# A change to a kernel

A Trainium2 kernel in raw Bass. Each change is traced through the code before it is run; then its result is given, and at the end why.

## The inputs

From the reference program:

~~~python
kernel_name = 'mk_conv_seq_d2_conv_nchw512_101b3e'
~~~

The reference program's inputs, by name, type and shape:

~~~text
x: float32 [8, 512, 32, 32]
L0_conv_gn_w: float32 [512]
L0_conv_gn_b: float32 [512]
L0_conv_qkv_w: float32 [1536, 512]
L0_conv_qkv_b: float32 [1536]
L0_conv_proj_w: float32 [512, 512]
L0_conv_proj_b: float32 [512]
L1_conv_wq: float32 [512, 512]
L1_conv_wk: float32 [512, 512]
L1_conv_wv: float32 [512, 512]
L1_conv_wo: float32 [512, 512]
L1_conv_ln_w: float32 [512]
L1_conv_ln_b: float32 [512]
~~~

## The kernel

This version passes the check below. Parts that the changes do not touch are left out, as marked.

~~~python
from contextlib import ExitStack
from dataclasses import dataclass
import numpy as np
import concourse.bass as bass
from concourse import mybir
ALU = mybir.AluOpType
ACT = mybir.ActivationFunctionType
F32 = mybir.dt.float32
F32R = mybir.dt.float32r
AX_X = mybir.AxisListType.X
P = 128
HALF = 512
BATCH, C, N = 8, 512, 1024
CT = C // P
NT = N // P
HEADS, HD = 8, 64
# ... lines 17 to 40 left out
def parts_by_step():
    at = {}
# ... lines 43 to 76 left out
W_SLOTS = 2
# ... lines 78 to 92 left out
def bank_events():
    events, at, last = [], 0, {}
# ... lines 95 to 138 left out
def attention_layer(nc, x, w_pieces, bias_half, bias_v, bias_o, gn_wb, x1, consts):
    ident, gmat, s_const = consts
    ctx, places = ExitStack(), ExitStack()
    def sb(name, shape, dt=F32):
        return places.enter_context(nc.sbuf_tensor(name, shape, dt))
# ... lines 144 to 147 left out
    xs = sb("x_tiles", [P, CT, N])
# ... lines 149 to 171 left out
    carry = sb("carry", [P, 1])
# ... lines 173 to 230 left out
    def tensor(pe, then):
# ... lines 232 to 250 left out
        def project(u, parts):
# ... lines 252 to 254 left out
            slot = m % W_SLOTS
            high, low = (oh, ol) if u[0] == "o" else (hh, hl)
            if 0 in parts:
# ... lines 258 to 260 left out
                else:
                    pe.wait_ge(s_w[slot], 32 * (m // W_SLOTS))
# ... lines 263 to 301 left out
        def take_first_max(i, n):
# ... lines 303 to 310 left out
            mm(ring[:, i % 2, n * HALF:(n + 1) * HALF], q1[:, 0, first:first + HALF - 3:4],
               k1[:, 0, n * HALF:(n + 1) * HALF], start=True, stop=True).then_inc(s_max, 1)
# ... lines 313 to 323 left out
        def scores(h, s):
# ... lines 325 to 327 left out
            else:
                pe.wait_ge(s_mx, 2 * (NT - AHEAD))
# ... lines 330 to 397 left out
        def last_output(t, out):
            m = PIECES.index(("o", BATCH - 1, t))
            slot = m % W_SLOTS
            pe.wait_ge(s_w[slot], 32 * (m // W_SLOTS))
# ... lines 402 to 412 left out
    def scalar(act, then):
        def split_high(w):
            raw, high, _ = place(w)
# ... lines 416 to 420 left out
        def exps(t):
            r = t % 2
            act.wait_ge(s_sc, t + 1)
            if t > 1:
                act.wait_ge(s_phu, t - 1)
            nc.scalar.activation(ph[:, r, :], ring[:, r, :], ACT.Exp, scale=ATT_SCALE).then_inc(s_ph, 1)
            if t > 1:
                act.wait_ge(s_pl, t - 1)
            nc.scalar.activation(p32[:, r, :], ring[:, r, :], ACT.Exp, scale=ATT_SCALE).then_inc(s_p32, 1)
# ... lines 430 to 435 left out
        def numer_denom(t):
# ... lines 437 to 440 left out
            nc.scalar.activation(nd[:, h % 2, i * HALF:(i + 1) * HALF], pv[:, :], ACT.Copy).then_inc(s_nd, 1)
# ... lines 442 to 467 left out
        def normed_full(b, t):
            act.wait_ge(s_gab, b + 1)
            a, c = gs[:, 6, t:t + 1], gs[:, 7, t:t + 1]
            nc.scalar.activation(xs[:, t, :], xs[:, t, :], ACT.Identity, bias=c, scale=a).then_inc(s_h32, 1)
        def normed_high(b, t):
# ... lines 473 to 478 left out
            nc.scalar.activation(hh[:, t, :], xs[:, t, :], ACT.Copy).then_inc(s_hh, 1)
# ... lines 480 to 524 left out
    def vector(dve, then):
        stt, tt = nc.vector.scalar_tensor_tensor, nc.vector.tensor_tensor
        def split_low(w):
            raw, high, low = place(w)
            dve.wait_ge(s_rawh, w + 1)
            tt(low, raw, high.bitcast(F32), ALU.subtract).then_inc(s_rawl, 1)
# ... lines 531 to 541 left out
        def top_of_halves(h, i):
            blocks = slice(4 * i, 4 * i + 4)
            dve.wait_ge(s_mx, (h * NT + 4 * i + 4) * 2)
# ... lines 545 to 580 left out
        def last_residual(t, out):
            dve.wait_ge(s_unit, unit(("o", BATCH - 1, t, 1)))
            dve.wait_ge(s_xin[t], xin(("r", BATCH - 1)))
            stt(out=xs[:, t, :], in0=out, scalar=bo[:, t:t + 1], in1=xs[:, t, :],
                op0=ALU.add, op1=ALU.add).then_inc(s_x1, 2)
        def residual(u):
            _, b, t, i = u
# ... lines 588 to 623 left out
        def tile_stats(b, t):
# ... lines 625 to 627 left out
            for i in range(2):
                nc.vector.bn_stats(bst[:, i, :], xs[:, t, i * HALF:(i + 1) * HALF]).then_inc(s_bn, 1)
# ... lines 630 to 632 left out
        def normed_low(b, t):
            dve.wait_ge(s_hh, bt((b, t)))
            tt(hl[:, t, :], xs[:, t, :], hh[:, t, :].bitcast(F32), ALU.subtract).then_inc(s_hl, 1)
# ... lines 636 to 643 left out
        def step(h, s):
# ... lines 645 to 660 left out
            if b < BATCH:
# ... lines 662 to 710 left out
        then(dve, lambda: o_low(ALL_PAIRS - 1), last_residual)
    def gpsimd(pool, then):
        def normalise(h):
            a = h % 2
            rows = slice(a * HD, (a + 1) * HD)
            pool.wait_ge(s_rb[a], 16 * (h // 2 + 1))
            pool.wait_ge(s_nd, 2 * h + 2)
            if a == 1:
                pool.wait_ge(s_rstd, min((h + 3) // HEADS + 1, BATCH))
            nc.gpsimd.tensor_tensor(on[rows, :], nd[rows, a, :], on[rows, :], ALU.mult).then_inc(s_on, 1)
# ... lines 721 to 733 left out
        for h in range(1, ALL_HEADS):
            b = h // HEADS + 1
            if h % HEADS == 5 and b < BATCH:
# ... lines 737 to 740 left out
    def sync(sp, early, then, raw4):
# ... lines 742 to 748 left out
        def store_split(w):
            _, high, low = place(w)
# ... lines 751 to 753 left out
            sp.dma_start(to[1], low.bitcast(F32)).then_inc(s_split[place_use(w)[0]], 16)
        def load_piece(m):
            slot = m % W_SLOTS
# ... lines 757 to 763 left out
            sp.dma_start(wh[:, slot, :].bitcast(F32), src[0]).then_inc(s_w[slot], 16)
            sp.dma_start(wl[:, slot, :].bitcast(F32), src[1]).then_inc(s_w[slot], 16)
        def twins(u):
            kind, n, i = u
            cols = slice(i * HALF, (i + 1) * HALF)
# ... lines 769 to 773 left out
        def max_to_row(h, i):
            sp.wait_ge(s_mtop, 2 * h + i + 1)
            row = q2[HD:HD + 1, q_slot(h), i * HALF:(i + 1) * HALF].bitcast(F32)
# ... lines 777 to 790 left out
        def rec_to_rows(h):
# ... lines 792 to 795 left out
            sp.dma_start(on[a * HD:(a + 1) * HD, :], rrow[a:a + 1, :].broadcast_to([HD, N])).then_inc(s_rb[a], 16)
        def load_x(b, t):
# ... lines 798 to 800 left out
            elif b > 1:
                sp.wait_ge(s_xout[t], xout(b - 2))
            sp.dma_start(xs[:, t, :], x[b, t * P:(t + 1) * P, :]).then_inc(s_xin[t], 16)
        def load_residual(b, t):
            if b + 1 < BATCH:
# ... lines 806 to 808 left out
            sp.dma_start(xs[:, t, :], x[b, t * P:(t + 1) * P, :]).then_inc(s_xin[t], 16)
        def store(b, t):
            sp.wait_ge(s_x1, oo(("o", b, t, 1)))
            sp.dma_start(x1[b, t * P:(t + 1) * P, :], xs[:, t, :]).then_inc(s_xout[t], 16)
        def after_store(b, t):
            if b + 2 < BATCH:
                load_x(b + 2, t)
        def step(h, s):
# ... lines 817 to 853 left out
            if h == ALL_HEADS - 3 and s == 0:
                for i in range(2):
                    for c in (2 * i, 2 * i + 1):
                        sp.wait_ge(s_xout[c], xout(BATCH - 2))
                    sp.dma_start(raw2[:, i, :, :], raw4[i]).then_inc(s_raw2, 16)
            if h % HEADS == 6 and s == 2 and h // HEADS + 1 < BATCH:
# ... lines 860 to 883 left out
        for t in range(CT):
            load_residual(BATCH - 1, t)
        rec_to_row(ALL_HEADS - 1)
        then(sp, lambda: rec_to_rows(ALL_HEADS - 1),
             lambda t: load_piece(PIECES.index(("o", BATCH - 1, t)) + W_SLOTS), lambda t: store(BATCH - 1, t))
    def tokens_before(b, c):
        return s_xout[c], xout(b)
    FIRST.append(FirstLayer(
        ctx, dict(tensor=tensor, scalar=scalar, vector=vector, gpsimd=gpsimd, sync=sync),
        dict(tiles=tiles, wv_p=wv_p, wo_p=wo_p),
        dict(s_sc=s_sc, s_p32=s_p32, s_pl=s_pl, s_plu=s_plu, s_mx=s_mx, s_nd=s_nd, s_kql=s_kql, s_vl=s_vl, s_ol=s_ol,
             s_oh=s_oh, s_on=s_on, s_x1=s_x1, s_unit=s_unit, s_mrow=s_mrow, s_raw2l=s_raw2l, s_raw2h=s_raw2h,
             stored=tokens_before, residual_done=lambda t: oo(("o", BATCH - 1, t, 1)),
# ... lines 897 to 899 left out
TOP = 256
RT = TOP // P
LN_EPS = 1e-5
TOP_SCALE = C ** -0.5
CLIP = 80.0
FINITE = 3.4028234663852886e38
def batch(b):
    return b if 0 <= b < BATCH else None
# ... lines 908 to 926 stand in the diff
SLOTS1 = 4
HELD = dict(t=3, w=3, rows=7, q=4, k=4, s=3, x=3)
def tile_slots():
    until, holder, slot, last = [1, 2, 3, 0], [None] * SLOTS1, {}, {}
    for n, u in enumerate(UNITS1):
        i = until.index(min(until))
        slot[u], last[u] = i, holder[i]
        until[i], holder[i] = n + HELD.get(u[0], 2), u
    return slot, last
SLOT1, HOLDER1 = tile_slots()
def top_layer(nc, x1, y, raw4, ln_wb, shapes_only, ident):
    first = FIRST.pop()
    mem, told = first.shared, first.signals
    with first.ctx as ctx:
        def sb(name, shape, dt=F32):
            return ctx.enter_context(nc.sbuf_tensor(name, shape, dt))
# ... lines 943 to 948 left out
        changed = [sb(f"x_changed{i}", [P, RT, C]) for i in range(2)]
        ys, xr = sb("y_tiles", [P, 2, N]), sb("x1_again", [P, 2, N])
        wq, wk = (sb(n, [P, 2, CT, C], F32R) for n in ("wq_parts", "wk_parts"))
        x1_tiles, ww = [], []
        for i in range(2):
            x1_tiles.append(sb(f"x1_full{i}", [P, 2, N]))
            ww.append(sb(f"w_part{i}", [P, CT, C], F32R))
        x1f = [x1_tiles[i][:, j, :] for i in range(2) for j in range(2)]
        sel, flags = sb("chosen", [P, NT, TOP], F32R), sb("flags", [P, N])
        xsp, lnb = sb("x_chosen_parts", [P, 2, CT, TOP], F32R), sb("ln_weight_bias", [P, 2, C])
        back, xrow = [], []
        for i in range(2):
            back.append(sb(f"x_back{i}", [P, NT // 2, C]))
            xrow.append(sb(f"x_rows_part{i}", [P, RT, C], F32R))
        q_t, k_t = (sb(n, [P, 2, CT, TOP], F32R) for n in ("q_turned_parts", "k_turned_parts"))
        a_t = whole(q_t[:, :, :, :])[:, 0:2 * RT * TOP].rearrange("p (a j r) -> p a j r", a=2, j=RT)
        tok = sb("token_rows", [P, 2, N])
        junk = flags[:, :].bitcast(BF16).rearrange("p (i x) -> p i x", i=2)
        qkn = sb("q_k_normed", [P, 2, RT, C])
        raw_row = whole(qkn[:, :, :, :])
        qn, kn = qkn[:, 0, :, :], qkn[:, 1, :, :]
        ex, sc = (flat(kn)[:, i * RT * TOP:(i + 1) * RT * TOP].rearrange("p (r c) -> p r c", r=RT) for i in range(2))
        fin = flat(qn)[:, 0:RT * TOP].bitcast(U32).rearrange("p (r c) -> p r c", r=RT)
        xsel = sb("x_chosen", [P, RT, C])
        xh = sb("x_high", [P, CT, N], F32R)
        with nc.sbuf_tensor("x_back_full", [P, CT, N], F32) as xf:
            pass
        xl = sb("x_low", [P, CT, N], F32R)
        ranks, lower = sb("rank_numbers", [P, TOP]), sb("lower_tokens", [P, P])
        equal = sb("equal_flags", [P, P])[:, :].bitcast(BF16).rearrange("p (i x) -> p i x", i=2)
# ... lines 979 to 990 stand in the diff
        d_imp, d_cnt, d_sel, d_id, d_lo, d_ln, d_sm, d_set, d_row, d_y = (
            sem(n) for n in ("d_imp", "d_cnt", "d_sel", "d_id", "d_lo", "d_ln", "d_sm", "d_set", "d_row", "d_y"))
        p_pow, p_xl = sem("p_pow"), sem("p_xl")
        a_w, d_w, s_wr, a_wqk, p_wqk, s_lnb = (
            sem(n) for n in ("a_w", "d_w", "s_wr", "a_wqk", "p_wqk", "s_lnb"))
        s_gath = [sem(f"s_gath{r}") for r in range(RT)]
        s_scat = [sem(f"s_scat{r}") for r in range(RT)]
        s_tokd = [sem(f"s_tokd{i}") for i in range(2)]
        s_back = [sem(f"s_back{i}") for i in range(2)]
# ... lines 1000 to 1002 left out
        ALL = range(BATCH)
        unit = Count([u for u in UNITS1 if u[0] != "o"])
        hi = lo = Count([u for u in UNITS1 if u[0] in SPLIT1])
        im = Count([(k, b) for b in ALL for k in ("probe", "zero", "guard")])
        cn = Count([(k, b) for b in ALL for k in [("c", t) for t in range(NT)] + ["s1", "s2"]])
# ... lines 1008 to 1010 left out
        sf = Count([(k, b) for b in ALL for k in ("scale", "probe", "zero", "guard", "clip", "max", "neg", "recip",
                                                   "norm0", "norm1")])
        def slot(u):
            return ring[:, SLOT1[u], :]
        def second_tensor(pe, last_output):
            mm, tr = nc.tensor.matmul, nc.tensor.transpose
            def free(u):
                w = HOLDER1[u]
                if w is None:
                    if SLOT1[u] < 2:
                        pe.wait_ge(told["s_p32"], TILES)
                    elif SLOT1[u] == 2:
                        pe.wait_ge(told["s_mx"], 2 * NT * ALL_HEADS)
# ... lines 1024 to 1027 left out
                else:
                    b = w[-1]
                    if w[0] == "t":
                        pe.wait_ge(a_sq, NT * b + 2 * w[1] + 2)
                    elif w[0] == "w":
                        pe.wait_ge(d_w, w[1] + 1)
                    elif w[0] == "o":
                        pe.wait_ge(told["s_x1"], told["residual_done"](w[1]))
                    elif w[0] == "rows":
                        pe.wait_ge(d_cnt, cn((("c", NT - 1), b)))
                    elif w[0] == "id":
                        pe.wait_ge(d_id, ids((1, b)))
                    elif w[0] == "x":
                        pe.wait_ge(a_xh, CT * b + w[1] + 1)
                    elif w[0] == "e":
                        pe.wait_ge(d_y, CT * b + w[1] + 1)
                    elif w[0] == "u":
                        pe.wait_ge(a_z, b + 1)
                    elif w[0] in ("q", "k"):
                        pe.wait_ge(d_ln, ln((w[0], "w1", b)))
                    elif w[0] == "s":
# ... lines 1049 to 1051 left out
                return slot(u)
            def to_tokens(u):
                _, i, b = u
# ... lines 1055 to 1058 left out
                for a in range(2):
                    for c in range(CT):
                        n = 2 * i + a
                        done = tr(out[:, a * C + c * P:a * C + (c + 1) * P], x1f[c][:, n * P:(n + 1) * P], ident[:, :])
                done.then_inc(s_unit, 1)
            def turn_back(u):
                _, c, b = u
                out = free(u)
                for n in range(NT):
                    if c == 0 and n % (NT // 2) == 0:
                        pe.wait_ge(s_back[n // (NT // 2)], 16 * (b + 1))
                    done = tr(out[:, n * P:(n + 1) * P], back[n // (NT // 2)][:, n % (NT // 2), c * P:(c + 1) * P],
                              ident[:, :])
                done.then_inc(s_unit, 1)
            def output(u):
                _, t, b = u
# ... lines 1075 to 1077 left out
                for c in range(CT):
# ... lines 1079 to 1081 left out
                    for i, (a, w) in enumerate(((0, xh), (0, xl), (1, xh))):
                        for n in range(2):
                            done = mm(out[:, n * HALF:(n + 1) * HALF], ww[a][:, c, t * P:(t + 1) * P],
                                      w[:, c, n * HALF:(n + 1) * HALF], start=(c == 0 and i == 0),
                                      stop=(c == CT - 1 and i == 2))
                done.then_inc(s_unit, 1)
            def spread_importance(u):
                out = free(u)
                pe.wait_ge(d_imp, im(("guard", u[1])))
                for t in range(NT):
                    done = tr(out[:, t * P:(t + 1) * P], imp[:, 1, t:t + 1].broadcast_to([P, P]), ident[:, :])
                done.then_inc(s_unit, 1)
            def chosen_numbers(u):
# ... lines 1095 to 1097 left out
                for t in range(NT):
                    done = mm(out[:, 0:TOP], numb[:, t:t + 1].broadcast_to([P, P]), sel[:, t, :],
                              start=(t == 0), stop=(t == NT - 1))
                done.then_inc(s_unit, 1)
            def to_channels(u, src):
                out = free(u)
                for c in range(CT):
                    for r in range(RT):
# ... lines 1106 to 1108 left out
            def product(u):
# ... lines 1110 to 1113 left out
                for i in range(2):
                    c = 2 * u[1] + i
                    for m in range(CT):
                        for n, (x, y) in enumerate(((0, 0), (0, 1), (1, 0))):
                            done = mm(out[:, i * HALF:(i + 1) * HALF], wv[:, x, m, c * P:(c + 1) * P], wo[:, y, m, :],
                                      start=(m == 0 and n == 0), stop=(m == CT - 1 and n == 2))
                done.then_inc(s_unit, 1)
            def project(u, w):
                out = free(u)
                pe.wait_ge(d_lo, lo(("xs", u[1])))
                for r in range(RT):
                    for c in range(CT):
                        l = [xsp[:, a, c, r * P:(r + 1) * P] for a in range(2)]
                        for i, (a, v) in enumerate(((0, 0), (0, 1), (1, 0))):
                            done = mm(out[:, r * C:(r + 1) * C], l[a], w(v, c), start=(c == 0 and i == 0),
                                      stop=(c == CT - 1 and i == 2))
                done.then_inc(s_unit, 1)
            def top_scores(u):
                out = free(u)
                pe.wait_ge(d_lo, lo(("qt", u[1])))
                pe.wait_ge(d_lo, lo(("kt", u[1])))
                for r in range(RT):
                    for c in range(CT):
                        for i, (a, v) in enumerate(((0, 0), (0, 1), (1, 0))):
                            done = mm(out[:, r * HALF:r * HALF + TOP], q_t[:, a, c, r * P:(r + 1) * P],
                                      k_t[:, v, c, :], start=(c == 0 and i == 0), stop=(c == CT - 1 and i == 2))
                done.then_inc(s_unit, 1)
            def turn_weights(u):
                out = free(u)
                pe.wait_ge(d_sm, sf(("norm1", u[1])))
                for j in range(RT):
                    for r in range(RT):
# ... lines 1146 to 1148 left out
            def change(u):
# ... lines 1150 to 1152 left out
                pe.wait_ge(d_lo, lo(("at", u[1])))
                for r in range(RT):
                    for j in range(RT):
                        for i, (a, v) in enumerate(((0, 0), (0, 1), (1, 0))):
                            done = mm(out[:, r * C:(r + 1) * C], a_t[:, a, j, r * P:(r + 1) * P], xrow[v][:, j, :],
                                      start=(j == 0 and i == 0), stop=(j == RT - 1 and i == 2))
                done.then_inc(s_unit, 1)
            for i in ROUNDS:
                for u in round_order(i):
# ... lines 1162 to 1164 left out
                    elif kind == "e":
                        output(u)
                    elif kind == "rows":
                        spread_importance(u)
                    elif kind == "id":
                        chosen_numbers(u)
                    elif kind == "x":
                        turn_back(u)
                    elif kind == "xs":
                        for r in range(RT):
                            pe.wait_ge(s_gath[r], 16 * (b + 1))
                        to_channels(u, xsel)
                    elif kind == "w":
                        product(u)
                    elif kind == "o":
                        last_output(u[1], free(u))
                    elif kind == "q":
# ... lines 1182 to 1184 left out
                    elif kind == "k":
# ... lines 1186 to 1188 left out
                    elif kind == "qt":
                        pe.wait_ge(d_ln, ln(("q", "b1", b)))
                        to_channels(u, qn)
                    elif kind == "kt":
                        pe.wait_ge(d_ln, ln(("k", "b1", b)))
                        to_channels(u, kn)
                    elif kind == "s":
                        top_scores(u)
                    elif kind == "at":
# ... lines 1198 to 1200 left out
        def second_scalar(act, last_o_high):
            act_ = nc.scalar.activation
            high_of = dict(xs=flat(xsp[:, 0, :, :]), qt=flat(q_t[:, 0, :, :]), kt=flat(k_t[:, 0, :, :]),
                           at=flat(a_t[:, 0, :, :]))
            def tokens(u):
                _, i, b = u
# ... lines 1207 to 1212 left out
                act_(tok[:, i % 2, :], slot(u), ACT.Copy).then_inc(a_tok, 1)
                for a in range(2):
                    if a == 0:
                        act.wait_ge(a_tok, m + 1)
                    if i == 0 and a == 0 and b > 0:
                        act.wait_ge(d_imp, im(("guard", b - 1)))
                    act_(slot(u)[:, a * C:(a + 1) * C], slot(u)[:, a * C:(a + 1) * C], ACT.Square,
                         accum_out=imp[:, 0, 2 * i + a:2 * i + a + 1]).then_inc(a_sq, 1)
            def turned_back(u):
                _, c, b = u
# ... lines 1223 to 1225 left out
                act_(xf[:, c, :], slot(u), ACT.Copy).then_inc(a_xf, 1)
                act_(xh[:, c, :], slot(u), ACT.Copy).then_inc(a_xh, 1)
            def rows_high(b):
                for r in range(RT):
                    act.wait_ge(s_gath[r], 16 * (b + 1))
                if b > 0:
                    act.wait_ge(s_unit, unit(("u", b - 1)))
                act_(flat(xrow[0][:, :, :]), flat(xsel[:, :, :]), ACT.Copy).then_inc(a_row, 1)
            def weighed(u):
                b = u[1]
                act.wait_ge(s_unit, unit(u))
                if b > 1:
                    for r in range(RT):
                        act.wait_ge(s_scat[r], 16 * (b - 1))
                act_(flat(changed[b % 2][:, :, :]), slot(u), ACT.Copy).then_inc(a_z, 1)
            def high(u):
                to = high_of[u[0]]
                act.wait_ge(s_unit, unit(u))
                act_(to, slot(u)[:, 0:to.shape[1]], ACT.Copy).then_inc(a_hi, 1)
            def exps(b):
                act.wait_ge(d_sm, sf(("neg", b)))
                for r in range(RT):
                    act_(ex[:, r, :], sc[:, r, :], ACT.Exp, bias=sm[:, 0, r:r + 1],
                         accum_out=sm[:, 1, r:r + 1]).then_inc(a_ex, 1)
            def product_high(j):
                act.wait_ge(s_unit, unit(("w", j, 0)))
                act_(ww_row[0][:, j * N:(j + 1) * N], slot(("w", j, 0)), ACT.Copy).then_inc(a_w, 1)
            def weights_high(i):
# ... lines 1254 to 1262 stand in the diff
                        product_high(u[1])
                        if u[1] == 0:
                            last_o_high()
                        else:
                            weights_high(0)
                            weights_high(1)
                    elif u[0] == "x":
                        turned_back(u)
                    elif u[0] == "u":
                        weighed(u)
                    elif u[0] in SPLIT1:
# ... lines 1274 to 1281 stand in the diff
                           qt=[flat(q_t[:, i, :, :]) for i in range(2)], kt=[flat(k_t[:, i, :, :]) for i in range(2)],
                           at=[flat(a_t[:, i, :, :]) for i in range(2)])
            def guard(b):
                dve.wait_ge(a_sq, NT * (b + 1))
                v.tensor_scalar(impf[:, :], imp[:, 0, :], 0.0, 0.0, ALU.mult, ALU.is_equal).then_inc(d_imp, 1)
                v.memset(imp[:, 1, :], 0.0).then_inc(d_imp, 1)
                dve.wait_ge(d_imp, im(("zero", b)))
                v.memset(carry[:, :], 0.0)
                v.copy_predicated(imp[:, 1, :], impf[:, :], imp[:, 0, :]).then_inc(d_imp, 1)
            def count(b, t):
                src = slot(("rows", b))
                if t == 0:
                    dve.wait_ge(s_unit, unit(("rows", b)))
                mine = imp[:, 1, t:t + 1]
                ones = junk[:, t % 2, :]
                if t > 1:
                    dve.wait_ge(d_cnt, cn((("c", t - 2), b)))
                if t > 0:
                    v.tensor_scalar(ones[:, 0:t * P], src[:, 0:t * P], mine, 0.0, ALU.is_ge, ALU.add,
                                    accum_out=cnt[:, 0, t:t + 1])
                v.tensor_scalar(ones[:, t * P:N], src[:, t * P:N], mine, 0.0, ALU.is_gt, ALU.add,
                                accum_out=cnt[:, 1, t:t + 1])
                v.scalar_tensor_tensor(out=equal[:, t % 2, :], in0=src[:, t * P:(t + 1) * P], scalar=mine,
                                       in1=lower[:, :], op0=ALU.is_equal, op1=ALU.mult,
                                       accum_out=cnt[:, 2, t:t + 1]).then_inc(d_cnt, 1)
            def choose(b):
                dve.wait_ge(d_cnt, cn((("c", NT - 1), b)))
                v.tensor_tensor(cnt[:, 3, :], cnt[:, 0, :], cnt[:, 1, :], ALU.add).then_inc(d_cnt, 1)
                dve.wait_ge(d_cnt, cn(("s1", b)))
                v.tensor_tensor(cnt[:, 4, :], cnt[:, 2, :], cnt[:, 3, :], ALU.add).then_inc(d_cnt, 1)
                dve.wait_ge(d_cnt, cn(("s2", b)))
                if b > 0:
                    dve.wait_ge(s_unit, unit(("id", b - 1)))
                for t in range(NT):
                    done = v.tensor_scalar(sel[:, t, :], ranks[:, :], cnt[:, 4, t:t + 1], None, ALU.is_equal)
                done.then_inc(d_sel, 1)
            def numbers(b):
                src = slot(("id", b))
                dve.wait_ge(s_unit, unit(("id", b)))
                for r in range(RT):
                    v.scalar_tensor_tensor(out=junk[:, r, 0:P], in0=src[:, r * P:(r + 1) * P], scalar=1.0,
# ... lines 1323 to 1332 stand in the diff
                                ALU.subtract).then_inc(d_row, 1)
            def y_tile(t, b):
                u, m = ("e", t, b), CT * b + t
                dve.wait_ge(s_unit, unit(u))
                dve.wait_ge(s_again[t % 2], 16 * (2 * b + t // 2 + 1))
                if m > 1:
                    dve.wait_ge(s_out[m % 2], 16 * (m // 2))
                else:
                    for c in range(CT):
                        dve.wait_ge(*told["stored"](BATCH - 1, c))
                v.tensor_tensor(ys[:, m % 2, :], slot(u), xr[:, t % 2, :], ALU.add).then_inc(d_y, 1)
            def low(u):
                to = part_of[u[0]]
                dve.wait_ge(a_hi, hi(u))
                v.tensor_tensor(to[1], slot(u)[:, 0:to[0].shape[1]], to[0].bitcast(F32), ALU.subtract
                                ).then_inc(d_lo, 1)
            def layer_norm(w, b):
                src, to = slot((w, b)), qn if w == "q" else kn
                dve.wait_ge(s_unit, unit((w, b)))
                for r in range(RT):
                    v.bn_stats(st[:, r, :], src[:, r * C:(r + 1) * C]).then_inc(d_ln, 1)
                    dve.wait_ge(d_ln, ln((w, f"s{r}", b)))
                    v.memset(carry[:, :], 0.0)
# ... lines 1356 to 1359 left out
                for r in range(RT):
                    v.scalar_tensor_tensor(out=to[:, r, :], in0=src[:, r * C:(r + 1) * C], scalar=mv[:, r, 0:1],
# ... lines 1362 to 1365 left out
            def softmax_in(b):
                src = slot(("s", b)).rearrange("p (r c) -> p r c", r=RT)[:, :, 0:TOP]
# ... lines 1368 to 1374 left out
                v.memset(carry[:, :], 0.0)
                v.copy_predicated(sc[:, :, :], fin[:, :, :], ex[:, :, :]).then_inc(d_sm, 1)
                step("guard")
# ... lines 1378 to 1382 left out
            def softmax_out(b):
                step = lambda k: dve.wait_ge(d_sm, sf((k, b)))
                dve.wait_ge(a_ex, RT * (b + 1))
                v.reciprocal(sm[:, 2, :], sm[:, 1, :]).then_inc(d_sm, 1)
                step("recip")
                for r in range(RT):
# ... lines 1389 to 1394 left out
            v.tensor_scalar(flags[:, 0:P], lower[:, :], 1.0, 0.0, ALU.mult, ALU.add,
                            accum_out=idf[:, 0:1]).then_inc(d_set, 1)
            dve.wait_ge(d_set, 3)
            for t in range(NT):
                done = v.tensor_scalar(numb[:, t:t + 1], idf[:, 0:1], float(t * P), None, ALU.add)
            done.then_inc(d_set, 1)
            def product_low(j):
                src = slot(("w", j, 0))
                dve.wait_ge(s_unit, unit(("w", j, 0)))
                dve.wait_ge(a_w, j + 1)
                v.tensor_tensor(ww_row[1][:, j * N:(j + 1) * N], src, ww_row[0][:, j * N:(j + 1) * N].bitcast(F32),
# ... lines 1406 to 1408 left out
            guard(0)
            for t in range(2):
                count(0, t)
            product_low(1)
            for t in range(2, NT):
# ... lines 1414 to 1466 stand in the diff
                nc.gpsimd.tensor_tensor(rs[:, 1, :], rs[:, 0, :], rs[:, 2, :], ALU.pow).then_inc(p_pow, 1)
            def gather(b):
                pool.wait_ge(d_id, ids(("whole", b)))
                for j in range(2):
                    pool.wait_ge(s_tokd[j], 16 * 2 * (b + 1))
                if b > 0:
                    pool.wait_ge(s_unit, unit(("xs", b - 1)))
                    pool.wait_ge(d_row, b)
                else:
# ... lines 1476 to 1490 stand in the diff
                    pool.wait_ge(a_xf, CT * b + c + 1)
                    pool.wait_ge(a_xh, CT * b + c + 1)
                    nc.gpsimd.tensor_tensor(xl[:, c, :], xf[:, c, :], xh[:, c, :].bitcast(F32),
                                            ALU.subtract).then_inc(p_xl, 1)
            def weights_low(i):
                row = (wq_row, wk_row)[i]
                pool.wait_ge(a_wqk, i + 1)
                nc.gpsimd.tensor_tensor(row[:, CT * C:2 * CT * C], raw_row, row[:, 0:CT * C].bitcast(F32),
                                        ALU.subtract).then_inc(p_wqk, 1)
            pool.wait_ge(d_set, 2)
            weights_low(0)
# ... lines 1502 to 1511 stand in the diff
                if b is not None:
                    scatter(b)
        def load(sp, b):
            for c in range(CT):
                if b > 0:
                    sp.wait_ge(s_unit, unit(("t", CT - 1, b - 1)))
                else:
                    sp.wait_ge(told["s_sc"], (ALL_HEADS - 2) * STEPS)
                sp.wait_ge(*told["stored"](b, c))
                sp.dma_start(x1f[c], x1[b, c * P:(c + 1) * P, :]).then_inc(s_in[c], 16)
        def second_sync_early(sp):
            load(sp, 0)
# ... lines 1524 to 1526 left out
        def second_sync(sp, last_reciprocals, last_piece, last_store):
            def load_again(b, c):
# ... lines 1529 to 1531 left out
                else:
                    sp.wait_ge(*told["stored"](BATCH - 1, 2 + n))
                sp.dma_start(xr[:, c % 2, :], x1[b, c * P:(c + 1) * P, :]).then_inc(s_again[c % 2], 16)
            def load_back(b):
                for r in range(RT):
                    sp.wait_ge(s_scat[r], 16 * (b + 1))
# ... lines 1538 to 1551 stand in the diff
                sp.wait_ge(d_y, m + 1)
                sp.dma_start(y[b, t * P:(t + 1) * P, :], ys[:, m % 2, :]).then_inc(s_out[m % 2], 16)
            def load_weights(i):
                if i == 0:
                    sp.wait_ge(told["s_on"], ALL_HEADS)
# ... lines 1557 to 1561 left out
            sp.dma_start(lnb[:, 0, :], ln_wb[0:1, :].broadcast_to([P, C])).then_inc(s_lnb, 16)
            sp.dma_start(lnb[:, 1, :], ln_wb[1:2, :].broadcast_to([P, C])).then_inc(s_lnb, 16)
            store_tokens(0, 0)
            store_tokens(0, 1)
            load_weights(0)
            store_tokens(0, 2)
            store_tokens(0, 3)
            load(sp, 1)
            last_piece(0)
            load_weights(1)
            last_piece(1)
            for t in range(CT - 1):
                last_store(t)
# ... lines 1575 to 1605 stand in the diff
        @block.tensor
        def _(pe):
            first.programs["tensor"](pe, second_tensor)
        @block.scalar
        def _(act):
            first.programs["scalar"](act, second_scalar)
        @block.vector
        def _(dve):
            first.programs["vector"](dve, second_vector)
        @block.gpsimd
        def _(pool):
            first.programs["gpsimd"](pool, second_gpsimd)
        @block.sync
        def _(sp):
            first.programs["sync"](sp, second_sync_early, second_sync, raw4)
def make_constants(nc, ctx):
# ... lines 1622 to 1624 left out
    with nc.Block() as block:
        @block.gpsimd
        def _(pool):
# ... lines 1628 to 1646 left out
def kernel(**inputs):
# ... lines 1648 to 1652 left out
    order = np.arange(P)
    arrays = dict(
        x=np.ascontiguousarray(a["x"].reshape(BATCH, C, N)),
        pieces=np.concatenate([_pieces(a["L0_conv_qkv_w"][2 * C:]), _pieces(a["L0_conv_qkv_w"][:2 * C]),
                               _pieces(a["L0_conv_proj_w"])]),
        bias_half=np.ascontiguousarray(qkv_b.reshape(3 * HEADS, HD).T),
        bias_v=columns(qkv_b[2 * C:]),
# ... lines 1660 to 1664 left out
        shapes=np.concatenate([np.tile(np.arange(TOP), (P, 1)), order[None, :] < order[:, None]],
# ... lines 1666 to 1668 left out
    ap = {name: nc.dram_tensor(f"in_{name}", v.shape, F32, kind="ExternalInput").ap() for name, v in arrays.items()}
    out = nc.dram_tensor("out", [BATCH, C, N], F32, kind="ExternalOutput").ap()
    x1 = nc.dram_tensor("x1", [BATCH, C, N], F32).ap()
# ... lines 1672 to 1678 left out
~~~

## The check

Each version is built for the chip and then run in the instruction-level simulator with its race detector on. The run must end, and the outputs must be finite and agree with the reference within bounds. A version can fail by a data race, a semaphore race, a deadlock, NaN or inf, wrong values, a read of memory that it has not written, or a refusal by the build. The simulator fills memory that was never written with NaN and refuses most reads of bytes that still belong to an earlier tile.

## Change 1, to the kernel above

~~~diff
--- before.py
+++ after.py
@@ -908,19 +908,19 @@
 def batches_of(i):
     return [batch(b) for b in (i + 2, i + 1, i, i - 1, i - 2)]
 BF16, U32 = mybir.dt.bfloat16, mybir.dt.uint32
-ROUNDS = range(-1, BATCH + 2)
+ROUNDS = range(-2, BATCH + 2)
 def round_order(i):
     t, a, b, c, d = batches_of(i)
-    if i < 0:
-        order = [("t", 0, a), ("t", 1, a), ("w", 0, a), ("t", 2, a), ("t", 3, a), ("w", 1, a), ("rows", a), ("o", 0, a),
-                 ("o", 1, a), ("id", a), ("t", 0, t), ("t", 1, t), ("o", 2, a), ("t", 2, t), ("t", 3, t), ("xs", a)]
-    elif i == 0:
-        order = [("rows", a), ("q", b), ("k", b), ("qt", b), ("o", 3, b), ("kt", b), ("s", b), ("t", 0, t), ("t", 1, t),
-                 ("id", a), ("at", b), ("t", 2, t), ("t", 3, t), ("xs", a), ("u", b)]
+    if i == -2:
+        order = [("t", 0, t), ("t", 1, t), ("w", 0, t), ("t", 2, t), ("t", 3, t), ("w", 1, t), ("rows", t), ("o", 0, t),
+                 ("o", 1, t), ("id", t)]
+    elif i == -1:
+        order = [("t", 0, t), ("t", 1, t), ("o", 2, a), ("t", 2, t), ("t", 3, t), ("xs", a), ("rows", t), ("o", 3, a)]
     else:
-        order = [("rows", a), ("q", b), ("k", b), ("e", 0, d), ("qt", b), ("e", 1, d), ("kt", b), ("e", 2, d), ("id", a),
-                 ("s", b), ("t", 0, t), ("t", 1, t), ("e", 3, d), ("at", b), ("t", 2, t), ("t", 3, t), ("x", 0, c),
-                 ("x", 1, c), ("x", 2, c), ("x", 3, c), ("xs", a), ("u", b)]
+        order = [("t", 0, t), ("t", 1, t), ("q", b), ("t", 2, t), ("t", 3, t), ("k", b), ("e", 0, d)]
+        order += [("id", a)] if i == 0 else []
+        order += [("rows", t), ("xs", a), ("qt", b), ("e", 1, d), ("kt", b), ("e", 2, d), ("s", b), ("e", 3, d),
+                  ("x", 0, c), ("x", 1, c), ("at", b), ("x", 2, c), ("x", 3, c), ("u", b), ("id", t)]
     return [u for u in order if u[-1] is not None]
 SPLIT1 = ("qt", "kt", "at", "xs")
 UNITS1 = [u for i in ROUNDS for u in round_order(i)]
@@ -979,12 +979,12 @@
         imp, impf = sb("importance", [P, 2, NT]), sb("importance_finite", [P, NT], U32)
         cnt, st = sb("counts", [P, 5, NT]), sb("ln_parts", [P, 2, 6])
         mv, rs, sm = sb("ln_mean_var", [P, RT, 2]), sb("ln_rstd", [P, 3, RT]), sb("softmax_small", [P, 4, RT])
-        idf, idx, carry = sb("id_full", [P, RT]), sb("id_whole", [P, 2, RT], U32), sb("carry1", [P, 1])
+        idf, idx, carry = sb("id_full", [P, RT]), sb("id_whole", [P, 3, RT], U32), sb("carry1", [P, 1])
         numb = sb("token_numbers", [P, NT], F32R)
         wq_row, wk_row = whole(wq[:, :, :, :]), whole(wk[:, :, :, :])
         ww_row = [flat(w[:, :, :]) for w in ww]
         ring = mem["tiles"]
-        xtok = [nc.dram_tensor(f"token_major{i}", [N, C], F32).ap() for i in range(3)]
+        xtok = [nc.dram_tensor(f"token_major{i}", [N, C], F32).ap() for i in range(4)]
         s_unit, s_load_w = sem("s_unit1"), sem("s_load_w")
         a_tok, a_sq, a_hi, a_ex, a_xf, a_xh, a_row, a_z = (
             sem(n) for n in ("a_tok", "a_sq", "a_hi", "a_ex", "a_xf", "a_xh", "a_row", "a_z"))
@@ -1254,9 +1254,9 @@
                 act.wait_ge(s_wr, 16 * (i + 1))
                 act_((wq_row, wk_row)[i][:, 0:CT * C], raw_row, ACT.Copy).then_inc(a_wqk, 1)
             for i in ROUNDS:
+                if 0 <= i < BATCH:
+                    rows_high(i)
                 for u in round_order(i):
-                    if u[0] == "rows" and i >= 0:
-                        rows_high(i)
                     if u[0] == "t":
                         tokens(u)
                     elif u[0] == "w":
@@ -1274,8 +1274,6 @@
                         if u[0] == "at":
                             exps(u[1])
                         high(u)
-                if i == BATCH - 2:
-                    rows_high(BATCH - 1)
         def second_vector(dve, last_o_low, last_residual):
             v = nc.vector
             part_of = dict(xs=[flat(xsp[:, i, :, :]) for i in range(2)],
@@ -1323,10 +1321,10 @@
                                            in1=ident[:, :], op0=ALU.mult, op1=ALU.mult,
                                            accum_out=idf[:, r:r + 1]).then_inc(d_id, 1)
                 dve.wait_ge(d_id, ids((1, b)))
-                if b > 1:
+                if b > 2:
                     for r in range(RT):
-                        dve.wait_ge(s_scat[r], 16 * (b - 1))
-                v.tensor_copy(idx[:, b % 2, :], idf[:, :]).then_inc(d_id, 1)
+                        dve.wait_ge(s_scat[r], 16 * (b - 2))
+                v.tensor_copy(idx[:, b % 3, :], idf[:, :]).then_inc(d_id, 1)
             def rows_low(b):
                 dve.wait_ge(a_row, b + 1)
                 v.tensor_tensor(flat(xrow[1][:, :, :]), flat(xsel[:, :, :]), flat(xrow[0][:, :, :]).bitcast(F32),
@@ -1414,53 +1412,62 @@
                 count(0, t)
             choose(0)
             last_residual(0, slot(("o", 0, 0)))
+            last_residual(1, slot(("o", 1, 0)))
             numbers(0)
-            last_residual(1, slot(("o", 1, 0)))
             last_residual(2, slot(("o", 2, 0)))
+            guard(1)
             low(("xs", 0))
+            for t in range(NT):
+                count(1, t)
+            choose(1)
+            last_residual(3, slot(("o", 3, 0)))
             dve.wait_ge(s_lnb, 16 * 2)
-            for i in ROUNDS[1:]:
-                _, a, b, _, d = batches_of(i)
-                if a is not None:
-                    guard(a)
+            for i in ROUNDS[2:]:
+                t, a, b, _, d = batches_of(i)
+                if a is not None and i > 0:
+                    numbers(a)
                 if b is not None:
                     rows_low(b)
-                if a is not None:
-                    for t in range(2):
-                        count(a, t)
-                if b is not None:
                     layer_norm("q", b)
-                if a is not None:
-                    for t in range(2, 4):
-                        count(a, t)
-                if b is not None:
                     layer_norm("k", b)
-                    low(("qt", b))
+                if i == 0:
+                    numbers(a)
                 if d is not None:
                     y_tile(0, d)
-                if b == 0:
-                    last_residual(3, slot(("o", 3, 0)))
+                if t is not None:
+                    guard(t)
+                    for n in range(2):
+                        count(t, n)
                 if a is not None:
-                    for t in range(4, NT):
-                        count(a, t)
-                    choose(a)
+                    low(("xs", a))
+                if b is not None:
+                    low(("qt", b))
+                if t is not None:
+                    for n in range(2, 4):
+                        count(t, n)
                 if b is not None:
                     low(("kt", b))
                 if d is not None:
                     y_tile(1, d)
-                if a is not None:
-                    numbers(a)
+                if t is not None:
+                    for n in range(4, 6):
+                        count(t, n)
                 if d is not None:
                     y_tile(2, d)
                 if b is not None:
                     softmax_in(b)
+                if t is not None:
+                    count(t, 6)
+                if b is not None:
                     softmax_out(b)
                 if d is not None:
                     y_tile(3, d)
+                if t is not None:
+                    count(t, 7)
                 if b is not None:
                     low(("at", b))
-                if a is not None:
-                    low(("xs", a))
+                if t is not None:
+                    choose(t)
         def second_gpsimd(pool):
             def rstd(w, b):
                 pool.wait_ge(d_ln, ln((w, "eps", b)))
@@ -1476,15 +1483,15 @@
                     pool.wait_ge(told["s_oh"], ALL_PAIRS)
                     pool.wait_ge(told["s_ol"], ALL_PAIRS)
                 for r in range(RT):
-                    nc.gpsimd.indirect_dma_start(xsel[:, r, :], None, xtok[b % 3],
-                                                 bass.IndirectOffsetOnAxis(idx[:, b % 2, r:r + 1], 0)
+                    nc.gpsimd.indirect_dma_start(xsel[:, r, :], None, xtok[b % 4],
+                                                 bass.IndirectOffsetOnAxis(idx[:, b % 3, r:r + 1], 0)
                                                  ).then_inc(s_gath[r], 16)
             def scatter(b):
                 pool.wait_ge(a_z, b + 1)
                 for r in range(RT):
                     pool.wait_ge(s_gath[r], 16 * (b + 1))
                 for r in range(RT):
-                    nc.gpsimd.indirect_dma_start(xtok[b % 3], bass.IndirectOffsetOnAxis(idx[:, b % 2, r:r + 1], 0),
+                    nc.gpsimd.indirect_dma_start(xtok[b % 4], bass.IndirectOffsetOnAxis(idx[:, b % 3, r:r + 1], 0),
                                                  changed[b % 2][:, r, :], None).then_inc(s_scat[r], 16)
             def x_low(b):
                 for c in range(CT):
@@ -1502,10 +1509,12 @@
             weights_low(1)
             for i in ROUNDS:
                 _, a, b, c, _ = batches_of(i)
+                if a is not None and i != 0:
+                    gather(a)
                 if b is not None:
                     rstd("q", b)
                     rstd("k", b)
-                if a is not None:
+                if i == 0:
                     gather(a)
                 if c is not None:
                     x_low(c)
@@ -1538,14 +1547,14 @@
                 if b > 0:
                     sp.wait_ge(s_unit, unit(("x", CT - 1, b - 1)))
                 for i in range(2):
-                    sp.dma_start(back[i][:, :, :], xtok[b % 3][i * HALF:(i + 1) * HALF, :].rearrange(
+                    sp.dma_start(back[i][:, :, :], xtok[b % 4][i * HALF:(i + 1) * HALF, :].rearrange(
                         "(n p) c -> p n c", p=P)).then_inc(s_back[i], 16)
             def store_tokens(b, i):
                 sp.wait_ge(a_tok, CT * b + i + 1)
-                if i == 0 and b > 2:
+                if i == 0 and b > 3:
                     for j in range(2):
-                        sp.wait_ge(s_back[j], 16 * (b - 2))
-                sp.dma_start(xtok[b % 3][2 * i * P:(2 * i + 2) * P, :].rearrange("(a p) c -> p a c", p=P),
+                        sp.wait_ge(s_back[j], 16 * (b - 3))
+                sp.dma_start(xtok[b % 4][2 * i * P:(2 * i + 2) * P, :].rearrange("(a p) c -> p a c", p=P),
                              tok[:, i % 2, :].rearrange("p (a c) -> p a c", a=2)).then_inc(s_tokd[i % 2], 16)
             def store(b, t):
                 m = CT * b + t
@@ -1575,31 +1584,29 @@
             for t in range(CT):
                 store_tokens(1, t)
             load(sp, 2)
-            for i in ROUNDS[1:]:
+            last_store(CT - 1)
+            for i in ROUNDS[2:]:
                 t, a, b, c, d = batches_of(i)
+                if t is not None:
+                    store_tokens(t, 0)
+                    store_tokens(t, 1)
                 if c is not None:
                     load_back(c)
                 if d is not None:
                     load_again(d, 0)
                     load_again(d, 1)
-                if b == 0:
-                    last_store(CT - 1)
+                if t is not None:
+                    store_tokens(t, 2)
+                    store_tokens(t, 3)
+                    if t + 1 < BATCH:
+                        load(sp, t + 1)
                 if d is not None:
                     store(d, 0)
                     load_again(d, 2)
                     store(d, 1)
                     load_again(d, 3)
                     store(d, 2)
-                if t is not None:
-                    store_tokens(t, 0)
-                    store_tokens(t, 1)
-                if d is not None:
                     store(d, 3)
-                if t is not None:
-                    store_tokens(t, 2)
-                    store_tokens(t, 3)
-                    if t + 1 < BATCH:
-                        load(sp, t + 1)
             for i in range(2):
                 sp.wait_ge(s_out[i], 16 * 2 * BATCH)
         block = ctx.enter_context(nc.Block())
~~~

### Trace

1. The hunks, in order.
- `ROUNDS` starts at -2, and `round_order` is rewritten. This feeds `UNITS1`, `SLOT1`, `HOLDER1`, `unit`, `hi` and `lo`.
- `idx` grows to three slots (8 more bytes per partition) and `xtok` to four DRAM buffers.
- Scalar: `rows_high(i)` moves to the head of each round, and the tail call goes.
- Vector: `numbers` waits on `s_scat` for `b - 2` and writes `idx[:, b % 3]`. The main loop is reordered, and `count(t, …)` now serves batch i+2.
- Pool: gather and scatter use `% 4` and `% 3`, and `gather` moves before `rstd` except in round 0.
- Sync: `load_back` and `store_tokens` use `% 4`, with the wait at `b > 3`. `last_store(CT - 1)` moves before the loop, and token stores move earlier.

2. Are the order counters still consistent? Each round of `UNITS1` yields xs, qt, kt, at. The vector calls `low` in the same order, and scalar walks `round_order` itself. Guards run 0, 1, then t = 2 to 7. `numbers` runs 0, 1 (in round 0), then 2 to 7. `rows_high(i)` covers 0 to 7 once each. The counters agree.

3. `idx` with three slots: `numbers(3)` overwrites slot 0, used by `gather(0)` and `scatter(0)`. It waits `s_scat[r] >= 16 * (3 - 2)`, so scatter 0 has landed. Could scatter 1 supply that count? `u1` follows `x` of batch 0 on TensorE. Its first transpose waits `s_back`, which follows `load_back(0)` and its wait `s_scat[r] >= 16`. So scatter 1 starts after scatter 0 has ended.

4. `xtok` with four buffers: `store_tokens(4, 0)` waits `s_back[j] >= 16 * (4 - 3)`, so `load_back(0)` is done reading buffer 0. Sync issues `load_back(0)` in round 1 and `store_tokens(4, 0)` in round 2, so the wait can be met.

5. Does `gather(a)` ahead of `rstd` block VectorE? In round 1 `gather(2)` waits for `numbers(2)` and `d_row >= 2`. VectorE runs `numbers(2)` and `rows_low(1)` before `layer_norm("q", 1)`, so both arrive without `rstd`. `rows_low(1)` needs `rows_high(1)`, which needs gather 1 and `u0`, both of round 0. In round 0 `gather(1)` stays behind `rstd`, as `numbers(1)` stands after the layer norms. No cycle there.

6. Now the PSUM slots, since `free(u)` makes TensorE wait on the earlier holder. `tile_slots` starts with `until = [1, 2, 3, 0]`.
Round -2 (n 0 to 9) ends at [11,13,9,10].
Round -1: t0→slot 2, t1→3, o2→0, t2→1 (holder rows0), t3→2, xs0→0, rows1→3, o3→1. State at n = 18: [17,19,17,23].
The o2 slot waits for `numbers(0)`, which comes before `last_residual(2)`. The t0 and t1 slots wait for residuals 0 and 1, both placed before `numbers(0)`. This round moves.

7. Round 0 (n 18 to 32): t0→0, t1→2, q→1, t2→0, t3→2, k→3 (holder rows1, counted in full before), id1→0, rows2→1 (holder q0), xs1→2, qt→0 (id1), kt→3 (k0), s→2 (xs1), at→0 (qt), u→3 (kt), id2→0 (at). State [34,32,32,33].
The vector order is layer norms, `numbers(1)`, `guard(2)`, counts, xs, qt, kt, softmax, at, `choose(2)`. Each holder is freed by vector work that needs only earlier TensorE units.

8. Round 1 (n 33 to 50, 18 units, no e): t0→1 (rows2), t1→2 (s0), q→3 (u0), t2→0 (id2), t3→1, k→2, rows3→0 until 46, xs→3, qt→1, kt→2, s→3, x0→1, x1→2, at→0 (rows3), x2→3, x3→1, u→0, id3→2. State [51,51,52,50].
Here `at1` waits for `count(3, 7)`. The vector reaches it right after `softmax_out(1)`, which `at1` needs anyway. Scalar's x0 and x1 used slots held by qt and kt, so scalar gets on to `exps(1)`. Round 1 completes.

9. Round 2 (t=4, a=3, b=2, c=1, d=0), with all 22 units:
- n51 t0→3 until 54; n52 t1→0 until 55; n53 q→1 until 57; n54 t2→2 until 57; n55 t3→3 until 58; n56 k→0 until 60.
- n57 e0→1 until 59; n58 rows4→2 until 58+7 = 65; n59 xs→3 until 61; n60 qt→1 until 62; n61 e1→0 until 63; n62 kt→3 until 64.
- n63 e2→1 until 65; n64 s→0 until 67; n65 e3→3 until 67. State [67,65,65,67].
- n66 x0: the first minimum is slot 1, holder e2, until 69. State [67,69,65,67].
- n67 x1: the minimum is slot 2, holder rows4.
So TensorE, before `("x", 1, 1)`, executes `pe.wait_ge(d_cnt, cn((("c", NT - 1), b)))` with b = 4.

10. Who raises that count? VectorE in round 2 issues `softmax_in(2)`, `count(4, 6)`, `softmax_out(2)`, `y_tile(3, 0)`, `count(4, 7)`. Only the last reaches the awaited value, and `softmax_out(2)` stands before it with `dve.wait_ge(a_ex, RT * (b + 1))`, that is 6.
Who raises `a_ex` to 6? `exps(2)`, issued on ScalarE only at `if u[0] == "at"`. In `round_order(2)` the scalar loop reaches `turned_back` for x0 and x1 before `at`.
`turned_back` copies `slot(u)`. Its wait lines are left out, but the data it copies is the transpose that TensorE has not issued, so a wait on that unit is required.

11. The ring is closed: TensorE at x1 waits for `count(4, 7)`; VectorE waits in `softmax_out(2)` for `exps(2)`; ScalarE waits at x1 for TensorE. Could TensorE run `at` first? It is in program order behind x1, and the scalar exps do not depend on it; they are merely queued behind x1. The Trainium skill's PSUM page says that the ScalarE and VectorE queues are strict FIFO, so neither passes its blocked entry. No other line increments `d_cnt` or `a_ex`.

12. Remaining places. `a_t` aliases `q_t`: `high(("qt", b))` follows `rows_high(b)`, which waits for `u(b-1)`. `junk` is shared by `numbers` and `count`: `choose` waits for c7 and `numbers` for its own `d_id` before the next writer. `sel`: `choose(t)` waits for `id(t-1)`. Operand kinds are unchanged, and the growth is 8 bytes. No earlier race appears.

13. Weighing: rounds -2 to 1 run through. In round 2 the new order gives x1 the slot of rows4 while `count(4, 7)` stands behind a softmax whose exponentials are queued behind x1. The cycle is fixed by program order and so holds on every schedule. The forecast is a hang, with the left-out wait in `turned_back` as the only unseen link.

Verdict before the run: it deadlocks (chance of passing: 5 in 100).

### Result

The version deadlocked.

~~~text
DeadlockException: Deadlock detected!
simulate(): machine quiescent with 24 timeline(s) still parked — deadlock:
  core 0 I-14679: parked on SemWait { wait: SyncWait { sync_type: semaphore, id: 186, ant_name: Some("d_cnt"), wait_mode: sem_ge_imm, wait_value: Some(48), wait_reg: None }, receive_overhead_ns: 29 }
  core 0 I-20794: parked on SemWait { wait: SyncWait { sync_type: semaphore, id: 175, ant_name: Some("s_unit1"), wait_mode: sem_ge_imm, wait_value: Some(64), wait_reg: None }, receive_overhead_ns: 4 }
  core 0 I-26899: parked on SemWait { wait: SyncWait { sync_type: semaphore, id: 180, ant_name: Some("a_ex"), wait_mode: sem_ge_imm, wait_value: Some(6), wait_reg: None }, receive_overhead_ns: 7 }
[cut]
~~~

## Trying a fix

Steps 9 to 11 found it: `d_cnt` 48 is `count(4, 7)`, `s_unit1` 64 is `("x", 1, 1)`, `a_ex` 6 is `exps(2)`. A repair is to free the exponentials from the x copies; issuing them at `"s"` keeps the new unit order.

~~~diff
--- before.py
+++ after.py
@@ -1272,7 +1272,7 @@
                         weighed(u)
                     elif u[0] in SPLIT1:
-                        if u[0] == "at":
-                            exps(u[1])
                         high(u)
+                    elif u[0] == "s":
+                        exps(u[1])
         def second_vector(dve, last_o_low, last_residual):
             v = nc.vector
~~~

At `"s"`, `exps(2)` needs only `softmax_in(2)`, whose units precede x0, so `count(4, 7)` can free x1's slot. Recounted slots repeat every 22 units in rounds 3 to 5, where x1 again follows rows; rounds 6 to 9 drain without a cycle. `exps` keeps its own wait and its order, and no memory is added. The remaining risk is a race or a left-out wait that the deadlock hid, which weighs little against the closed cycle. Chance of passing: 86 in 100.

The patched version passed the check.

The run confirms that the version ends and passes in the simulator; it was not run on a chip. The patch cures the fault, and no waits are added. One branch serves every batch, so rounds 3 to 5, where x1 again follows rows, need no further mending. What is given up is the new version's chance to run the copies of x0 and x1 before `exps`. The change's unit order and its orders on VectorE, Pool and sync all stay.

## Why change 1 failed

The deciding rule comes from the code: where engines run in program order, work that frees a slot must not wait for work queued behind the slot's next user. The PSUM page calls the ScalarE and VectorE queues strict FIFO, so a chip would hang as well (not run). Before the change, "at" preceded the "x" units of its round, and the counts came before `softmax_in`.

The trace in hindsight. The forecast was right, and by the real cause. Steps 9 to 11 decided it, and their slot numbers hold when recounted. Two sentences of the trace are too broad, though neither changes the forecast. Step 7 says that each holder is freed by vector work, but `free` waits for ScalarE's `a_sq` where the holder is a "t" unit. Step 11 says that no other line increments `d_cnt`, but two lines of `choose` do; `choose(4)` stands behind `count(4, 7)`, so they cannot break the cycle.

Step 10 rested on the left-out wait lines of `turned_back`; the parked wait on `s_unit1` bears that inference out. The pass of the patched version agrees with step 12, which named no earlier race.

To carry over. When work orders change on several in-order engines that share ring slots, recompute each slot's previous holder until the pattern repeats, and again through the rounds that drain. Then check that whatever frees it does not wait on work queued behind the new holder or behind its consumer.
